# Forward pass of macaron transformer layers with attention and mixture of experts

A Trainium2 kernel in raw Bass, and a series of changes to it. Each change is traced through the code, then its result is given.

The kernel runs ten phases in turn: attention phases, routing, expert feed-forward phases and a final combine, passing rows between them through DRAM. In an attention phase every engine runs the same software pipeline over 16 sequences, with a short lead, so one iteration holds several blocks at different stages. PE writes PSUM, with the region `misc` reused many times per iteration; the scalar and vector engines read it back, Pool does small arithmetic and the row gathers and scatters, and the sync engine issues DMAs. An expert phase looks up each row block's expert in a table and runs transpose, up projection, activation, second transpose and down projection through two- and four-deep buffers. Within a phase, ordering between engines comes from counting semaphores, where `after(b)` gives the count due once block b is done.

## The inputs

The reference program's inputs, by name, type and shape:

~~~text
L0_attn_x: float32 [16, 256, 128]
L0_attn_W_qkv: float32 [384, 128]
L0_attn_W_o: float32 [128, 128]
L0_ffn_ln1_g: float32 [128]
L0_ffn_ln1_b: float32 [128]
L0_ffn_ln2_g: float32 [128]
L0_ffn_ln2_b: float32 [128]
L0_ffn_wq: float32 [128, 128]
L0_ffn_bq: float32 [128]
L0_ffn_wk: float32 [128, 128]
L0_ffn_bk: float32 [128]
L0_ffn_wv: float32 [128, 128]
L0_ffn_bv: float32 [128]
L0_ffn_wo: float32 [128, 128]
L0_ffn_bo: float32 [128]
L0_ffn_gate_w: float32 [128, 8]
L0_ffn_gate_b: float32 [8]
L0_ffn_w1: float32 [8, 128, 512]
L0_ffn_b1: float32 [8, 512]
L0_ffn_w2: float32 [8, 512, 128]
L0_ffn_b2: float32 [8, 128]
L1_attn_Wqkv: float32 [384, 128]
L1_attn_bqkv: float32 [384]
L1_attn_Wout: float32 [128, 128]
L1_attn_bout: float32 [128]
L1_ffn_gate_W: float32 [8, 128]
L1_ffn_w1_e: float32 [8, 128, 512]
L1_ffn_w3_e: float32 [8, 128, 512]
L1_ffn_w2_e: float32 [8, 512, 128]
L1_ffn_w1_s: float32 [8, 128, 64]
L1_ffn_w3_s: float32 [8, 128, 64]
L1_ffn_w2_s: float32 [8, 64, 128]
~~~

## The kernel

This version passes the check below. Parts that the changes do not touch are left out, as marked.

~~~python
from contextlib import ExitStack
import concourse.bass as bass
from concourse import mybir
F32 = mybir.dt.float32
BF16 = mybir.dt.bfloat16
I32 = mybir.dt.int32
U16 = mybir.dt.uint16
ALU = mybir.AluOpType
ACT = mybir.ActivationFunctionType
AX = mybir.AxisListType.X
P = 128
SEQS, SEQ, D = 16, 256, 128
TILES = SEQS * SEQ // P
HEADS, HD = 16, 8
PAIRS = HEADS // 2
SCALE = HD ** -0.5
EPS = 1e-5
EXPERTS, FF = 8, 512
CHUNKS = FF // P
GROUPS = 4
REGION = SEQS * SEQ + P
SPARE = EXPERTS * REGION
SHARED = SPARE + EXPERTS * P
SLOTS = SHARED + SEQS * SEQ
# ... lines 25 to 27 left out
PART_ROWS = 6 * HD
POS_ROW = 2 * PART_ROWS
MAX_ROW = POS_ROW + 12
SCORE_K = MAX_ROW + 2
SHARED_BLOCKS = (0, TILES)
BLOCKS = tuple(SHARED_BLOCKS[n] + (n + 1) * TILES + EXPERTS - 1 for n in range(2))
BIG = 1.0e30
DEEP = 3
LEAD = 7
BO, BV0, BVZ, BV1, BOUT, GATEB, REV, TRI8, REGB, FLOOR, NPAD = 0, 128, 256, 384, 512, 640, 648, 656, 720, 728, 730
MULT128 = 732
BLOCKNO = MULT128 + 32
CONSTS = BLOCKNO + 72
G1, B1, BQ0, BK0, G2, B2, BQ1, BK1 = range(8)
class Count:
    def __init__(self, sem, per, passed=None):
        self.sem, self.per, self.passed = sem, per, passed
    def after(self, b, k=None):
        return b * self.per + (self.per if k is None else k)
def begun(b):
    return not isinstance(b, int) or b >= 0
def stand_apart(eng, count, b):
    if not isinstance(b, int):
        eng.sem_inc(count.passed, 1)
# ... lines 52 to 67 left out
def allocate(nc, ctx, t):
    c = Chip()
    def sb(name, shape, dt):
        return ctx.enter_context(nc.sbuf_tensor(name, shape, dt))
# ... lines 72 to 94 left out
    c.ps = ctx.enter_context(nc.psum_tensor("ps", [P, 8, 512], F32))
    c.rows = nc.dram_tensor("rows", (SLOTS, D), F32).ap()
    c.outs = nc.dram_tensor("outs", (BLOCKS[1] * P, D), F32).ap()
    c.parts = nc.dram_tensor("parts", (DEEP, 2, 3, 2, HD, PAIRS * SEQ), BF16).ap()
# ... lines 99 to 102 left out
    c.weights = ctx.enter_context(nc.semaphore("weights"))
    return c
def load_phase(nc, c, t):
    with ExitStack() as ctx:
        def sb(name, shape, dt):
            return ctx.enter_context(nc.sbuf_tensor(name, shape, dt))
        loaded = ctx.enter_context(nc.semaphore("loaded"))
        zeroed = ctx.enter_context(nc.semaphore("zeroed"))
        split = ctx.enter_context(nc.semaphore("split"))
# ... lines 112 to 135 left out
        def _(dve):
# ... lines 137 to 153 left out
            for n, (dst, src) in enumerate(steps):
# ... lines 155 to 162 left out
                ins.then_inc(split, 1)
def run_pipeline(eng, body, last, lead=4):
    for i in range(lead):
        body(i, i % DEEP)
# ... lines 167 to 171 left out
def live(b):
    return not isinstance(b, int) or 0 <= b < SEQS
class Chain(Count):
    def begin(self):
        self.k = 0
# ... lines 177 to 180 left out
    def so_far(self, b):
        return self.after(b, self.k)
    def end(self):
        assert self.k == self.per, (self.sem, self.k, self.per)
class Phase:
    def __init__(self, nc, ctx, n):
# ... lines 187 to 189 left out
        self.passed = self.semaphore("waits_passed")
# ... lines 191 to 193 left out
    def semaphore(self, name):
        self.sems.append(self.nc.alloc_semaphore(f"{name}_{self.n}"))
        return self.sems[-1]
    def sb(self, name, shape, dt=F32):
        return self.ctx.enter_context(self.nc.sbuf_tensor(f"{name}_{self.n}", shape, dt))
    def count(self, name, per):
        return Count(self.semaphore(name), per, self.passed)
    def chain(self, name, per):
        return Chain(self.semaphore(name), per, self.passed)
def spread(ap, n, at):
    return ap.unsqueeze(at).broadcast_to([*ap.shape[:at], n, *ap.shape[at:]])
class Front:
# ... lines 206 to 225 left out
    def gather(self, nc, pool, b, r):
# ... lines 227 to 229 left out
        if begun(b - DEEP):
# ... lines 231 to 233 left out
            stand_apart(pool, self.y_landed, b - DEEP)
        nc.gpsimd.tensor_copy(self.idx[:, r, :, :], c.posn[:, bass.ds(b * 2, 2), :]).then_inc(self.idx_copied.sem, 1)
        pool.wait_ge(self.idx_copied.sem, self.idx_copied.after(b))
        stand_apart(pool, self.idx_copied, b)
# ... lines 238 to 246 left out
    def combine(self, nc, dve, b, r):
        if not live(b):
            return
        c, ch = self.c, self.stat_steps
        x = c.X[:, bass.ds(b * 2, 2), :]
        ch.begin()
        if self.terms:
            dve.wait_ge(self.y_landed.sem, self.y_landed.after(b))
        if self.terms == 1:
            ch.step(nc.vector.scalar_tensor_tensor(x, self.y[:, r, 0, :, :], 0.5, x, ALU.mult, ALU.add))
            dve.wait_ge(ch.sem, ch.so_far(b))
            stand_apart(dve, ch, b)
        if self.terms == 3:
            for k in range(2):
                for t in range(2):
                    xt = c.X[:, bass.ds(b * 2 + t, 1), :].rearrange("p a d -> p (a d)")
                    gate = c.gates[:, bass.ds(b * 2 + t, 1), k:k + 1].rearrange("p a d -> p (a d)")
                    ins = nc.vector.scalar_tensor_tensor(xt, self.y[:, r, k, t, :], gate, xt, ALU.mult, ALU.add)
                ch.step(ins)
                dve.wait_ge(ch.sem, ch.so_far(b))
            ch.step(nc.vector.scalar_tensor_tensor(x, self.y[:, r, 2, :, :], 0.25 / EXPERTS, x, ALU.mult, ALU.add))
            dve.wait_ge(ch.sem, ch.so_far(b))
            stand_apart(dve, ch, b)
        for t in range(2):
            ins = nc.vector.bn_stats(self.stats[:, t, :], c.X[:, bass.ds(b * 2 + t, 1), :].rearrange("p a d -> p (a d)"))
        ch.step(ins)
        dve.wait_ge(ch.sem, ch.so_far(b))
        stand_apart(dve, ch, b)
        for t in range(2):
            ins = nc.vector.bn_aggr(self.mv[:, t, :], self.stats[:, t, :])
        ch.step(ins)
        ch.end()
    def rsqrt(self, nc, pool, b):
# ... lines 280 to 299 left out
        ch.end()
    def normalise(self, nc, dve, b, out=None):
        if not live(b):
            return
        dve.wait_ge(self.rs_steps.sem, self.rs_steps.after(b))
        out = self.n if out is None else out
        for t in range(2):
            x = self.c.X[:, bass.ds(b * 2 + t, 1), :].rearrange("p a d -> p (a d)")
            mean = self.mv[:, t, 0:1]
            if self.twice:
                a = self.c.A[:, bass.ds(b * 2 + t, 1), :].rearrange("p a d -> p (a d)")
                ins = nc.vector.tensor_scalar(a, x, mean, self.rs[:, 1, t:t + 1], ALU.subtract, ALU.mult)
                if t:
                    ins.then_inc(self.a_ready.sem, 1)
        for t in range(2):
            x = self.c.X[:, bass.ds(b * 2 + t, 1), :].rearrange("p a d -> p (a d)")
            rs = self.rs[:, 6 if self.twice else 1, t:t + 1]
            ins = nc.vector.tensor_scalar(out[:, t, :], x, self.mv[:, t, 0:1], rs, ALU.subtract, ALU.mult)
        ins.then_inc(self.n_ready.sem, 1)
    def add_bo(self, nc, pool, b):
        if not self.twice or not live(b):
# ... lines 321 to 325 left out
class Route:
    def __init__(self, ph, c, layer):
        self.c, self.layer, self.k = c, layer, layer + 1
        E = EXPERTS
# ... lines 330 to 353 left out
    def moments(self, nc, dve, b, src):
        ch = self.stat_steps
        ch.begin()
        for t in range(2):
            ins = nc.vector.bn_stats(self.stats[:, t, :], src(t))
        ch.step(ins)
        dve.wait_ge(ch.sem, ch.so_far(b))
        stand_apart(dve, ch, b)
        for t in range(2):
            ins = nc.vector.bn_aggr(self.mv[:, t, :], self.stats[:, t, :])
        ch.step(ins)
        ch.end()
    def rsqrt(self, nc, pool, b):
# ... lines 367 to 377 left out
        ch.end()
    def normalise(self, nc, dve, b, r, src):
        if not live(b):
            return
        dve.wait_ge(self.rs_steps.sem, self.rs_steps.after(b))
        if begun(b - 1):
            dve.wait_ge(self.scattered.sem, self.scattered.after(b - 1))
            if self.layer:
                dve.wait_ge(self.shared_out.sem, self.shared_out.after(b - 1))
        for t in range(2):
            ins = nc.vector.tensor_scalar(self.rows[:, r, t, :], src(t), self.mv[:, t, 0:1], self.rs[:, 1, t:t + 1],
                                          ALU.subtract, ALU.mult)
        ins.then_inc(self.rows_ready.sem, 1)
    def transpose(self, nc, pe, b, r, bank):
        pe.wait_ge(self.rows_ready.sem, self.rows_ready.after(b))
        for t in range(2):
            ins = nc.tensor.transpose(bank[:, t * P:(t + 1) * P], self.rows[:, r, t, :], self.c.idf[:, :])
        ins.then_inc(self.hT_done.sem, 1)
# ... lines 396 to 447 left out
    def counts(self, nc, pe, b, bank):
# ... lines 449 to 453 left out
        nc.tensor.matmul(bank[:, 2 * E:3 * E], c.ones[:, :], m[:, 0, :], start=True, stop=False)
        nc.tensor.matmul(bank[:, 2 * E:3 * E], c.ones[:, :], m[:, 1, :], start=False, stop=True).then_inc(
            self.counted.sem, 1)
    def take_slots(self, nc, dve, b, bank):
# ... lines 458 to 484 left out
    def scatter(self, nc, pool, b, r):
# ... lines 486 to 490 left out
        if begun(b - 1):
            pool.wait_ge(self.scattered.sem, self.scattered.after(b - 1))
            stand_apart(pool, self.scattered, b - 1)
        nc.gpsimd.tensor_copy(self.idx[:, :, :], c.slots[:, bass.ds(b * 2, 2), :]).then_inc(self.idx_copied.sem, 1)
        pool.wait_ge(self.idx_copied.sem, self.idx_copied.after(b))
        stand_apart(pool, self.idx_copied, b)
# ... lines 497 to 509 left out
def attention_phase(nc, c, t, n, kind, terms, layer):
    with ExitStack() as ctx:
# ... lines 512 to 552 left out
        def keys(qt):
            return kind.keys[qt]
        @block.sync
        def _(sp):
# ... lines 557 to 563 left out
            def body(i, r):
                b, rb = i - 3, (r - 3) % DEEP
                if live(b):
                    sp.wait_ge(mT_taken.sem, mT_taken.after(b))
                    for par in range(2):
                        sp.dma_start(c.q[MAX_ROW + par:MAX_ROW + par + 1, rb, :, :],
# ... lines 570 to 600 left out
            def body(i, r):
                f.gather(nc, pool, i, r)
                if live(i - 1):
                    pool.wait_ge(qk_taken.sem, qk_taken.after(i - 1))
                    stand_apart(pool, qk_taken, i - 1)
                    split.begin()
                    split.step(nc.gpsimd.tensor_tensor(rest[:, 0, :, :], qk[:, :, :], part[:, 0, :, :], ALU.subtract))
                    split.step(nc.gpsimd.tensor_tensor(part[:, 1, :, :], qk[:, :, :], part[:, 0, :, :], ALU.subtract))
                    pool.wait_ge(split.sem, split.so_far(i - 1))
                    stand_apart(pool, split, i - 1)
                    split.step(nc.gpsimd.tensor_tensor(part[:, 2, :, :], rest[:, 0, :, :], part[:, 1, :, :],
                                                       ALU.subtract))
                    split.end()
                f.rsqrt(nc, pool, i)
                if rt:
                    rt.scatter(nc, pool, i - 5, (r - 5) % DEEP)
                f.add_bo(nc, pool, i)
                if rt:
                    rt.rsqrt(nc, pool, i - 4)
# ... lines 620 to 623 left out
        def _(act):
            def body(i, r):
                for u in range(8):
# ... lines 627 to 642 left out
                    if u == 0 and live(i - 1):
                        act.wait_ge(qk_done.sem, qk_done.after(i - 1))
                        if begun(i - 2):
                            act.wait_ge(split.sem, split.after(i - 2))
# ... lines 647 to 652 left out
                        else:
                            ins = nc.scalar.activation(qk[:, :, :], misc[:, :].rearrange("p (w q) -> p w q", w=2),
                                                       ACT.Copy)
                        ins.then_inc(qk_cut.sem, 1)
                        act.wait_ge(qk_cut.sem, qk_cut.after(i - 1))
                        nc.scalar.activation(part[:, 0, :, :], qk[:, :, :], ACT.Copy).then_inc(qk_taken.sem, 1)
                    if u == 1 and live(i - 3):
# ... lines 660 to 662 left out
                        nc.scalar.activation(mT[:, :], misc16[0:HEADS, 0:2 * P], ACT.Copy,
                                             scale=-1.0).then_inc(mT_taken.sem, 1)
                        if kind.band:
                            nc.scalar.activation(em[:, (r - 3) % DEEP, :, :, :], mb[:, :, :, :], ACT.Exp,
# ... lines 667 to 671 left out
                    if u == 6 and live(i - 4):
                        if begun(i - 4):
                            act.wait_ge(onT_done.sem, onT_done.after(i - 4))
                        nc.scalar.activation(onT[:, :], misc[:, 0:2 * P], ACT.Copy).then_inc(onT_taken.sem, 1)
                    if u == 7 and live(i):
                        act.wait_ge(nT_done.sem, nT_done.after(i))
                        if kind.full:
                            ins = nc.scalar.activation(nT[:, :], misc[:, 0:2 * P], ACT.Identity,
                                                       bias=c.col[:, B1:B1 + 1], scale=c.col[:, G1:G1 + 1])
                        else:
                            ins = nc.scalar.activation(nT[:, :], misc[:, 0:2 * P], ACT.Copy)
                        ins.then_inc(nT_taken.sem, 1)
            run_pipeline(act, body, SEQS + 4, LEAD)
        @block.vector
        def _(dve):
            def tile(b, k):
                if kind.full:
                    return a1[:, k, :]
                return c.X[:, bass.ds(b * 2 + k, 1), :].rearrange("p a d -> p (a d)")
            def divide_tile(b, rb, qt):
                dve.wait_ge(o_turned.sem, o_turned.after(b, qt + 1))
                turned = misc[:, :].rearrange("p (j g e) -> p j g e", j=4, g=GROUPS)
                denom = turned[:, :, :, HD]
                if qt == 0:
                    divide.begin()
                if kind.band:
                    dve.wait_ge(em_done.sem, em_done.after(b))
                    e = em[:, rb, qt, :, :].rearrange("p r (j h) -> p j h r", j=4)
                    for h in range(2):
                        ins = nc.vector.scalar_tensor_tensor(den[:, :, 2 * h:2 * h + 2], e[:, :, h, :],
                                                             c.bc[:, NPAD + qt:NPAD + qt + 1],
                                                             denom[:, :, 2 * h:2 * h + 2], ALU.mult, ALU.add)
                    divide.step(ins)
                    dve.wait_ge(divide.sem, divide.so_far(b))
                    denom = den[:, :, :]
                divide.step(nc.vector.reciprocal(rden[:, :, :], denom))
                dve.wait_ge(divide.sem, divide.so_far(b))
                divide.step(nc.vector.tensor_tensor(o[:, qt, :].rearrange("p (j g e) -> p j g e", j=4, g=GROUPS),
                                                    turned[:, :, :, 0:HD], spread(rden[:, :, :], HD, 3), ALU.mult))
                if qt == 1:
                    divide.end()
            def body(i, r):
                for s in range(16):
                    if s == 0:
                        if live(i - 3):
                            b = i - 3
                            dve.wait_ge(first_max.sem, first_max.after(b))
                            if kind.band and begun(b - 1):
                                dve.wait_ge(em_done.sem, em_done.after(b - 1))
                            max_steps.begin()
# ... lines 722 to 725 left out
                                    max_steps.step(ins)
                                dve.wait_ge(max_steps.sem, max_steps.so_far(b))
                            max_steps.step(nc.vector.tensor_copy(mb[:, :, :, :], m[:, :, :, :]))
                            max_steps.end()
                    if s == 6 and rt:
                        rt.choices(nc, dve, i - 5, misc)
                    if s == 8 and rt:
                        rt.take_slots(nc, dve, i - 5, misc)
                    if s == 9 and live(i - 1):
                        dve.wait_ge(v_done.sem, v_done.after(i - 1))
                        if begun(i - 1 - DEEP):
                            dve.wait_ge(pv_done.sem, pv_done.after(i - 1 - DEEP))
                        bv = {"full": BV0, "causal": BVZ, "band": BV1}[kind.name]
                        bias = c.bc[:, bv:bv + D].rearrange("p (h e) -> p h e", h=HEADS)
                        for k in range(2):
                            ins = nc.vector.tensor_tensor(
                                c.v[:, (r - 1) % DEEP, k, :, 0:HD],
                                misc[:, k * D:(k + 1) * D].rearrange("p (h e) -> p h e", h=HEADS), bias, ALU.add)
                        ins.then_inc(v_taken.sem, 1)
                    if s == 3:
                        f.combine(nc, dve, i, r)
                    if s == 11:
                        f.normalise(nc, dve, i)
                    if s in (10, 12) and live(i - 4):
                        divide_tile(i - 4, (r - 4) % DEEP, (s - 10) // 2)
                    if s == 14 and live(i - 4):
                        b = i - 4
                        dve.wait_ge(out_done.sem, out_done.after(b))
                        y = misc[:, 0:2 * D].rearrange("p (k d) -> p k d", k=2)
                        x = c.X[:, bass.ds(b * 2, 2), :]
                        add_steps.begin()
                        if kind.full:
                            dve.wait_ge(f.a_bo.sem, f.a_bo.after(b))
                            add_steps.step(nc.vector.tensor_tensor(a1[:, :, :], y, c.A[:, bass.ds(b * 2, 2), :], ALU.add))
                            dve.wait_ge(add_steps.sem, add_steps.so_far(b))
                            add_steps.step(nc.vector.scalar_tensor_tensor(x, a1[:, :, :], 0.5, x, ALU.mult, ALU.add))
                        else:
                            add_steps.step(nc.vector.tensor_tensor(x, y, x, ALU.add))
                            if kind.band:
                                dve.wait_ge(add_steps.sem, add_steps.so_far(b))
                                add_steps.step(nc.vector.tensor_tensor(x, x, spread(c.bc[:, BOUT:BOUT + D], 2, 1),
                                                                       ALU.add))
                        add_steps.end()
                        if rt:
                            dve.wait_ge(add_steps.sem, add_steps.so_far(b))
                            stand_apart(dve, add_steps, b)
                            rt.moments(nc, dve, b, lambda k: tile(b, k))
                    if s == 1 and rt:
                        rt.normalise(nc, dve, i - 5, (r - 5) % DEEP, lambda k: tile(i - 5, k))
                    b = i - 2
                    if live(b):
                        qt, u = s // 8, s % 8
                        count = keys(qt)[1]
                        dve.wait_ge(first_done.sem, first_done.after(b, s + 1))
                        if s == 0:
                            if begun(b - 1):
                                dve.wait_ge(max_steps.sem, max_steps.after(b - 1))
                        ins = nc.vector.reduce_max(m[:, qt, :, u],
                                                   first_ps[s % 2][:, 0:2 * count].rearrange("p (h k) -> p h k", h=2), AX)
                        ins.then_inc(first_max.sem, 1)
            run_pipeline(dve, body, SEQS + 4, LEAD)
        @block.tensor
        def _(pe):
            def score(out, lhsT, rhs, mask):
                nc_ins = nc.tensor.matmul(out, lhsT, rhs, start=True, stop=mask is None)
                if mask is not None:
                    at, cols_ = mask
                    nc_ins = nc.tensor.matmul(out[:, at[0]:at[1]], c.idb[:, :], cols_, start=False, stop=True)
                return nc_ins
            def first(b, rb, s):
                qt, u = s // 8, s % 8
                lo, count = keys(qt)
# ... lines 798 to 811 left out
            def second(b, rb, u):
# ... lines 813 to 828 left out
                ins.then_inc(second_done.sem, 1)
            def values(b, rb, j):
                pe.wait_ge(exp_done.sem, exp_done.after(b, 2 * j + 2))
                if j == 0:
                    pe.wait_ge(v_taken.sem, v_taken.after(b))
                    if begun(b - 1):
                        pe.wait_ge(pv_taken.sem, pv_taken.after(b - 1))
                if j == 2:
                    pe.wait_ge(pv_taken.sem, pv_taken.after(b, 1))
                for kt, lo, count, opens in kind.sums:
                    for g in range(GROUPS):
                        at = kind.at[kt] + lo - kind.queries[kt][0]
                        to = (j % 2) * SEQ + lo
                        ins = nc.tensor.matmul(pv_ps[32 * g:32 * g + 32, to:to + count],
                                               c.v[:, rb, kt, 4 * j + g, :],
                                               prob[:, (2 * j + g // 2) % 4, g % 2, at:at + count],
                                               start=opens, stop=not opens or kt == 1)
                ins.then_inc(pv_done.sem, 1)
            def body(i, r):
                for s in range(16):
                    u = s // 2
                    if s % 2 == 0:
                        b, unit = (i - 4, u + 5) if u < 3 else (i - 3, u - 3)
                        if live(b):
                            second(b, (r - 4 if u < 3 else r - 3) % DEEP, unit)
                    if live(i - 2):
                        first(i - 2, (r - 2) % DEEP, s)
                    if s in (3, 7, 11, 15):
                        b, j = (i - 4, 2 + s // 4) if s < 8 else (i - 3, s // 4 - 2)
                        if live(b):
                            values(b, (r - 4 if s < 8 else r - 3) % DEEP, j)
                    if s == 0 and live(i - 1):
                        pe.wait_ge(nT_taken.sem, nT_taken.after(i - 1))
                        for w in range(2):
                            ins = nc.tensor.matmul(misc[:, w * SEQ:(w + 1) * SEQ], c.wqkv[:, which, w * D:(w + 1) * D],
                                                   nT[:, :], start=True, stop=True)
                        ins.then_inc(qk_done.sem, 1)
                    if s == 2 and live(i - 3):
                        pe.wait_ge(max_steps.sem, max_steps.after(i - 3))
                        if live(i - 1):
                            pe.wait_ge(qk_cut.sem, qk_cut.after(i - 1))
                        elif live(i - 5):
                            pe.wait_ge(add_steps.sem, add_steps.after(i - 5, 1))
                        for qt in range(2):
                            ins = nc.tensor.transpose(misc16[0:HEADS, qt * P:(qt + 1) * P],
                                                      mb[:, qt, :, :].rearrange("p r u -> p (r u)"), c.idb[:, :])
                        ins.then_inc(mT_done.sem, 1)
                    if s == 3 and rt and live(i - 5):
                        if live(i - 3):
                            pe.wait_ge(mT_taken.sem, mT_taken.after(i - 3))
                        else:
                            pe.wait_ge(add_steps.sem, add_steps.after(i - 5, 1))
                        rt.transpose(nc, pe, i - 5, (r - 5) % DEEP, misc)
                    if s == 5 and rt and live(i - 5):
                        rt.logits(nc, pe, i - 5, misc)
                    if s == 7 and rt and live(i - 5):
                        rt.counts(nc, pe, i - 5, misc)
                    if s == 8 and live(i - 1):
                        if rt and live(i - 5):
                            pe.wait_ge(rt.slots.sem, rt.slots.after(i - 5, 2))
                        elif live(i - 3):
                            pe.wait_ge(mT_taken.sem, mT_taken.after(i - 3))
                        else:
                            pe.wait_ge(qk_cut.sem, qk_cut.after(i - 1))
                        for k in range(2):
                            ins = nc.tensor.matmul(misc[:, k * D:(k + 1) * D], nT[:, k * P:(k + 1) * P],
                                                   c.wqkv[:, which, 2 * D:3 * D], start=True, stop=True)
                        ins.then_inc(v_done.sem, 1)
                    if s in (9, 11) and live(i - 4):
                        qt = (s - 9) // 2
                        if begun(i - 4):
                            pe.wait_ge(pv_taken.sem, pv_taken.after(i - 4))
                        if qt == 1:
                            pe.wait_ge(divide.sem, divide.after(i - 4, divide.per // 2))
                        elif live(i - 1):
                            pe.wait_ge(v_taken.sem, v_taken.after(i - 1))
                        elif rt and live(i - 5):
                            pe.wait_ge(rt.slots.sem, rt.slots.after(i - 5, 2))
                        elif live(i - 3):
                            pe.wait_ge(mT_taken.sem, mT_taken.after(i - 3))
                        else:
                            pe.wait_ge(add_steps.sem, add_steps.after(i - 5, 1))
                        for j in range(4):
                            ins = nc.tensor.transpose(misc[:, j * P:(j + 1) * P], oT[:, j, qt * P:(qt + 1) * P],
                                                      c.idf[:, :])
                        ins.then_inc(o_turned.sem, 1)
                    if s == 12 and live(i - 4):
                        pe.wait_ge(divide.sem, divide.after(i - 4))
                        for k in range(2):
                            ins = nc.tensor.transpose(misc[:, k * P:(k + 1) * P], o[:, k, :], c.idf[:, :])
                        ins.then_inc(onT_done.sem, 1)
                    if s == 13 and live(i - 4):
                        pe.wait_ge(onT_taken.sem, onT_taken.after(i - 4))
                        for k in range(2):
                            ins = nc.tensor.matmul(misc[:, k * D:(k + 1) * D], onT[:, k * P:(k + 1) * P],
                                                   c.wo[:, which, :], start=True, stop=True)
                        ins.then_inc(out_done.sem, 1)
                    if s == 15 and live(i):
                        pe.wait_ge(f.n_ready.sem, f.n_ready.after(i))
                        if live(i - 4):
                            pe.wait_ge(add_steps.sem, add_steps.after(i - 4, 1))
                        elif live(i - 1):
                            pe.wait_ge(v_taken.sem, v_taken.after(i - 1))
                        for k in range(2):
                            ins = nc.tensor.transpose(misc[:, k * P:(k + 1) * P], f.n[:, k, :], c.idf[:, :])
                        ins.then_inc(nT_done.sem, 1)
            run_pipeline(pe, body, SEQS + 4, LEAD)
def route_phase(nc, c, t, n):
# ... lines 937 to 945 left out
            def body(i, r):
                rt.scatter_shared(nc, sp, i - 2, (r - 2) % DEEP)
# ... lines 948 to 951 left out
            def body(i, r):
                f.rsqrt(nc, pool, i - 1)
                f.gather(nc, pool, i, r)
                rt.scatter(nc, pool, i - 3, (r - 3) % DEEP)
# ... lines 956 to 959 left out
            def body(i, r):
                rt.take_slots(nc, dve, i - 3, count_ps)
                rt.choices(nc, dve, i - 2, logit_ps)
                b, rb = i - 1, (r - 1) % DEEP
                if live(b):
                    dve.wait_ge(f.rs_steps.sem, f.rs_steps.after(b))
                    if begun(b - DEEP):
                        dve.wait_ge(rt.scattered.sem, rt.scattered.after(b - DEEP))
                        dve.wait_ge(rt.shared_out.sem, rt.shared_out.after(b - DEEP))
                    for k in range(2):
                        x = c.X[:, bass.ds(b * 2 + k, 1), :].rearrange("p a d -> p (a d)")
                        ins = nc.vector.tensor_scalar(rt.rows[:, rb, k, :], x, f.mv[:, k, 0:1], f.rs[:, 1, k:k + 1],
                                                      ALU.subtract, ALU.mult)
                    ins.then_inc(rt.rows_ready.sem, 1)
                f.combine(nc, dve, i, r)
# ... lines 975 to 977 left out
            def body(i, r):
                rt.gate_exp(nc, act, i - 3)
                rt.take_hT(nc, act, i - 2, hT_ps)
# ... lines 981 to 983 left out
            def body(i, r):
                if live(i - 3):
                    rt.counts(nc, pe, i - 3, count_ps)
                if live(i - 2):
                    rt.transpose(nc, pe, i - 2, (r - 2) % DEEP, hT_ps)
                    rt.logits(nc, pe, i - 2, logit_ps)
            run_pipeline(pe, body, SEQS + 2, LEAD)
def moe_phase(nc, c, t, n, layer):
    E = EXPERTS
# ... lines 993 to 995 left out
    with ExitStack() as ctx:
# ... lines 997 to 1025 left out
        block = ctx.enter_context(nc.Block())
        def alive(b):
            return not isinstance(b, int) or 0 <= b < blocks
        lead = 6
        turns = (blocks - 2 - lead) // 4
        def pipeline(eng, body):
            for k in range(-2, lead):
                body(0, k)
            with eng.Fori(0, turns) as turn:
                for k in range(lead, lead + 4):
                    body(turn, k)
            for k in range(lead + 4 * turns, blocks + 1):
                body(0, k)
        def moved(counts, turn, k):
            return counts[k % 4].sem, counts[k % 4].after(turn + k // 4)
        def table_entry(eng, which, b, top):
            return eng.value_load(c.table[0:1, which, bass.ds(b, 1)], min_val=0, max_val=top)
        @block.vector
        def _(dve):
            table.begin()
            def step(ins):
                table.step(ins)
                dve.wait_ge(table.sem, table.so_far(0))
            def bc(at, k):
                return c.bc[:, at:at + k]
# ... lines 1051 to 1082 left out
            table.end()
            def body(turn, k):
                i = turn * 4 + k
                if alive(i):
                    dve.wait_ge(h_turned.sem, h_turned.after(i))
                    nc.vector.tensor_copy(hidT[:, k % 2, :], hT_ps[k % 2]).then_inc(h_taken.sem, 1)
                if alive(i - 1):
                    if begun(i - 1):
                        dve.wait_ge(down_done.sem, down_done.after(i - 1))
                    if k - 5 >= 0:
                        dve.wait_ge(*moved(y_out, turn, k - 5))
                    nc.vector.tensor_copy(y[:, (k - 1) % 4, :], y_ps[:, 0:D]).then_inc(y_taken.sem, 1)
                if layer and alive(i + 1):
                    dve.wait_ge(act_done.sem, act_done.after(i + 1))
                    nc.vector.tensor_tensor(hid[:, (k + 1) % 2, :], sg[:, (k + 1) % 2, :], up_ps[(k + 1) % 2][1],
                                            ALU.mult).then_inc(hid_done.sem, 1)
            pipeline(dve, body)
        @block.scalar
        def _(act):
            def body(turn, k):
                i = turn * 4 + k
                if alive(i + 1):
                    act.wait_ge(up_done.sem, up_done.after(i + 1))
                    if layer:
                        ins = nc.scalar.activation(sg[:, (k + 1) % 2, :], up_ps[(k + 1) % 2][0], ACT.Silu)
                    else:
                        if begun(i - 1):
                            act.wait_ge(h_turned.sem, h_turned.after(i - 1))
                        ins = nc.scalar.activation(hid[:, (k + 1) % 2, :], up_ps[(k + 1) % 2][0], ACT.Relu)
                    ins.then_inc(act_done.sem, 1)
                if alive(i + 2):
                    act.wait_ge(x_turned.sem, x_turned.after(i + 2))
                    if layer:
                        ins = nc.scalar.activation(xT[:, k % 2, :], xT_ps[:, 0:P], ACT.Copy)
                    else:
                        ins = nc.scalar.activation(xT[:, k % 2, :], xT_ps[:, 0:P], ACT.Identity,
                                                   bias=c.col[:, B2:B2 + 1], scale=c.col[:, G2:G2 + 1])
                    ins.then_inc(x_taken.sem, 1)
            pipeline(act, body)
        @block.sync
        def _(sp):
            sp.wait_ge(table_ready.sem, table_ready.after(0))
            for e in range(E):
                at = sp.value_load(c.padrow[0:1, e:e + 1], min_val=0, max_val=SPARE - P)
                sp.dma_start(c.rows[bass.ds(at, P), :], c.zero[:, :]).then_inc(padded.sem, 16)
            sp.wait_ge(padded.sem, padded.after(0))
            def load(turn, k):
                at = table_entry(sp, 0, turn * 4 + k, SLOTS - P)
                sp.dma_start(x_in[:, k % 4, :], c.rows[bass.ds(at, P), :]).then_inc(x_landed[k % 4].sem, 16)
            for k in range(3):
                load(0, k)
            def body(turn, k):
                i = turn * 4 + k
                if alive(i + 5):
                    sp.wait_ge(x_turned.sem, x_turned.after(i + 1))
                    load(turn, k + 5)
                if alive(i - 1):
                    if begun(i - 1):
                        sp.wait_ge(y_taken.sem, y_taken.after(i - 1))
                    sp.dma_start(c.outs[bass.ds((i - 1) * P, P), :], y[:, (k - 1) % 4, :]).then_inc(y_out[(k - 1) % 4].sem, 16)
            pipeline(sp, body)
            for b in range(blocks - 4, blocks):
                sp.wait_ge(*moved(y_out, 0, b))
        @block.tensor
        def _(pe):
            hidden = hid_done if layer else act_done
            pe.wait_ge(c.weights, 16 * (layer + 1))
            pe.wait_ge(table_ready.sem, table_ready.after(0))
            def body(turn, k):
                i = turn * 4 + k
                if alive(i + 1):
                    e = table_entry(pe, 1, i + 1, E - 1 + layer)
                    pe.wait_ge(x_taken.sem, x_taken.after(i + 1))
                    if begun(i - 1):
                        pe.wait_ge(hidden.sem, hidden.after(i - 1))
                    for w in range(ups):
                        ins = nc.tensor.matmul(up_ps[(k + 1) % 2][w], xT[:, (k + 1) % 2, :],
                                               c.w[:, bass.ds(e * stride + w * FF, FF)], start=True, stop=bool(layer))
                        if not layer:
                            ins = nc.tensor.matmul(up_ps[(k + 1) % 2][w], c.three[:, :],
                                                   c.b0[:, bass.ds(e * B0, FF)], start=False, stop=True)
                    ins.then_inc(up_done.sem, 1)
                if alive(i):
                    pe.wait_ge(hidden.sem, hidden.after(i))
                    if begun(i - 2):
                        pe.wait_ge(h_taken.sem, h_taken.after(i - 2))
                    for f in range(CHUNKS):
                        ins = nc.tensor.transpose(hT_ps[k % 2][:, f * P:(f + 1) * P],
                                                  hid[:, k % 2, f * P:(f + 1) * P], c.idf[:, :])
                    ins.then_inc(h_turned.sem, 1)
                if alive(i - 1):
                    e = table_entry(pe, 1, i - 1, E - 1 + layer)
                    if begun(i - 1):
                        pe.wait_ge(h_taken.sem, h_taken.after(i - 1))
                    if begun(i - 2):
                        pe.wait_ge(y_taken.sem, y_taken.after(i - 2))
                    for f in range(CHUNKS):
                        ins = nc.tensor.matmul(y_ps[:, 0:D], hidT[:, (k - 1) % 2, f * P:(f + 1) * P],
                                               c.w[:, bass.ds(e * stride + (ups * FF + f * D), D)], start=f == 0,
                                               stop=bool(layer) and f == CHUNKS - 1)
                    if not layer:
                        ins = nc.tensor.matmul(y_ps[:, 0:D], c.three[:, :], c.b0[:, bass.ds(e * B0 + FF, D)],
                                               start=False, stop=True)
                    ins.then_inc(down_done.sem, 1)
                if alive(i + 2):
                    pe.wait_ge(*moved(x_landed, turn, k + 2))
                    pe.wait_ge(x_taken.sem, x_taken.after(i + 1))
                    nc.tensor.transpose(xT_ps[:, 0:P], x_in[:, (k + 2) % 4, :], c.idf[:, :]).then_inc(x_turned.sem, 1)
            pipeline(pe, body)
def final_phase(nc, c, t, n):
    with ExitStack() as ctx:
        ph = Phase(nc, ctx, n)
        f = Front(ph, c, 3, False, False)
        stored = ph.count("stored", 16)
        block = ctx.enter_context(nc.Block())
        @block.gpsimd
        def _(pool):
            for b in range(SEQS):
                if b:
                    pool.wait_ge(f.y_landed.sem, f.y_landed.after(b - 1))
                f.gather(nc, pool, b, b % DEEP)
        @block.vector
        def _(dve):
            for b in range(SEQS):
                f.combine(nc, dve, b, b % DEEP)
        @block.sync
        def _(sp):
            for b in range(SEQS):
                sp.wait_ge(f.stat_steps.sem, f.stat_steps.after(b, 3))
                sp.dma_start(t["out"].rearrange("(n p) d -> p n d", p=P)[:, 2 * b:2 * b + 2, :],
                             c.X[:, 2 * b:2 * b + 2, :]).then_inc(stored.sem, 16)
            if begun(SEQS - 1):
                sp.wait_ge(stored.sem, stored.after(SEQS - 1))
def macaron(nc, t, stop=99):
    with ExitStack() as ctx:
        c = allocate(nc, ctx, t)
        load_phase(nc, c, t)
        phases = [lambda n: attention_phase(nc, c, t, n, Kind("full"), 0, 0),
                  lambda n: moe_phase(nc, c, t, n, 0),
                  lambda n: attention_phase(nc, c, t, n, Kind("causal"), 1, None),
                  lambda n: attention_phase(nc, c, t, n, Kind("full"), 0, 0),
                  lambda n: moe_phase(nc, c, t, n, 0),
                  lambda n: route_phase(nc, c, t, n),
                  lambda n: moe_phase(nc, c, t, n, 1),
                  lambda n: attention_phase(nc, c, t, n, Kind("band"), 3, 1),
                  lambda n: moe_phase(nc, c, t, n, 1),
                  lambda n: final_phase(nc, c, t, n)]
        for n, phase in enumerate(phases[:stop]):
            phase(n)
def lay_out(inputs):
# ... lines 1233 to 1237 left out
    def over_partitions(*rows):
        return np.ascontiguousarray(np.broadcast_to(np.concatenate(rows)[None, :], (P, sum(len(r) for r in rows))))
    turn = np.arange(D).reshape(PAIRS, 2, HD).transpose(1, 2, 0).reshape(D)
    def qkv(wq, wk, wv):
        return np.concatenate([wq[:, turn], wk[:, turn], wv], axis=1)
    l0, l1 = i["L0_attn_W_qkv"].T, i["L1_attn_Wqkv"].T
    wqkv = np.stack([qkv(i["L0_ffn_wq"], i["L0_ffn_wk"], i["L0_ffn_wv"]),
                     qkv(l0[:, 0:D], l0[:, D:2 * D], l0[:, 2 * D:]),
                     qkv(l1[:, 0:D], l1[:, D:2 * D], l1[:, 2 * D:])], axis=1)
# ... lines 1247 to 1302 left out
def kernel(**inputs):
# ... lines 1304 to 1307 left out
    t = {k: nc.dram_tensor(f"in_{k}", v.shape, mybir.dt.from_np(v.dtype), kind="ExternalInput").ap()
         for k, v in arrays.items()}
    t["out"] = nc.dram_tensor("out_x", (SEQS * SEQ, D), F32, kind="ExternalOutput").ap()
# ... lines 1311 to 1314 left out
~~~

## The check

Each version is built for the chip and then run in the instruction-level simulator with its race detector on. The run must end, and the outputs must be finite and agree with the reference within bounds. A version can fail by a data race (a PSUM bank conflict among them), a semaphore race, a deadlock, NaN or inf, wrong values, a read of memory that it has not written, or a refusal by the build. The simulator fills memory that was never written with NaN and refuses most reads of bytes that still belong to an earlier tile.

## Change 1, to the kernel above

~~~diff
--- before.py
+++ after.py
@@ -770,8 +770,8 @@
                             dve.wait_ge(add_steps.sem, add_steps.so_far(b))
                             stand_apart(dve, add_steps, b)
                             rt.moments(nc, dve, b, lambda k: tile(b, k))
-                    if s == 1 and rt:
-                        rt.normalise(nc, dve, i - 5, (r - 5) % DEEP, lambda k: tile(i - 5, k))
+                    if s == 15 and rt:
+                        rt.normalise(nc, dve, i - 4, (r - 4) % DEEP, lambda k: tile(i - 4, k))
                     b = i - 2
                     if live(b):
                         qt, u = s // 8, s % 8
~~~

The change moves rt.normalise from s == 1, one iteration after its block's rt.moments, to s == 15 of the iteration that runs those moments. Two things are to be checked: whether the rs_steps, scattered and shared_out counts it awaits can be reached without any later vector step, and whether the rt.rows slot it writes has been read by all users of its previous block.

At s == 15 of iteration i the call handles block i - 4 and waits for `rs_steps` of i - 4 and for `scattered`, with layer 1 also `shared_out`, of i - 5. Pool's body i calls `f.rsqrt` for i, `rt.scatter` for i - 5, `f.add_bo` for i and `rt.rsqrt` for i - 4, in that order. On the vector queue these draw on `f.combine` at s == 3, `rt.take_slots` at s == 8, `f.normalise` at s == 11 and `rt.moments` at s == 14. The shared rows of i - 5 were written one iteration earlier. Every vector producer stands before s == 15.

Slot (i - 4) % 3 last held block i - 7. `scatter` waits for its predecessor's count, so `scattered` of i - 5 covers i - 7. Block i - 4 has no rows yet, so `shared_out` counts only blocks through i - 5. PE's `rt.transpose` of i - 7 ran in iteration i - 2. At s == 14 DVE awaited `out_done` from PE's s == 13 matmul of iteration i, and the Trainium skill's TensorE page states that matmuls complete in program order. The slot is free.

Verdict: it passes the check.

Result: the version passed the check.

## Change 2, on top of change 1

This one passes the check and is taken as given; some later changes start from it.

~~~diff
--- before.py
+++ after.py
@@ -744,7 +744,7 @@
                         ins.then_inc(v_taken.sem, 1)
                     if s == 3:
                         f.combine(nc, dve, i, r)
-                    if s == 11:
+                    if s == 5:
                         f.normalise(nc, dve, i)
                     if s in (10, 12) and live(i - 4):
                         divide_tile(i - 4, (r - 4) % DEEP, (s - 10) // 2)
@@ -1148,10 +1148,21 @@
             hidden = hid_done if layer else act_done
             pe.wait_ge(c.weights, 16 * (layer + 1))
             pe.wait_ge(table_ready.sem, table_ready.after(0))
+            expert = {}
+            def look_up(turn, first, count):
+                _, values = nc.values_load_multi_w_load_instructions(
+                    c.table[0:1, 1, bass.ds(turn * 4 + first, count)], engines=[mybir.EngineType.PE],
+                    min_val=0, max_val=E - 1 + layer, skip_runtime_bounds_check_because="the table holds experts only")
+                for k in range(count):
+                    expert[first + k] = values[k]
             def body(turn, k):
                 i = turn * 4 + k
+                if k == -2:
+                    look_up(0, 0, lead + 1)
+                if k in (lead, lead + 4 * turns):
+                    look_up(turn, k - 1, 6)
                 if alive(i + 1):
-                    e = table_entry(pe, 1, i + 1, E - 1 + layer)
+                    e = expert[k + 1]
                     pe.wait_ge(x_taken.sem, x_taken.after(i + 1))
                     if begun(i - 1):
                         pe.wait_ge(hidden.sem, hidden.after(i - 1))
@@ -1162,6 +1173,10 @@
                             ins = nc.tensor.matmul(up_ps[(k + 1) % 2][w], c.three[:, :],
                                                    c.b0[:, bass.ds(e * B0, FF)], start=False, stop=True)
                     ins.then_inc(up_done.sem, 1)
+                if alive(i + 2):
+                    pe.wait_ge(*moved(x_landed, turn, k + 2))
+                    pe.wait_ge(x_taken.sem, x_taken.after(i + 1))
+                    nc.tensor.transpose(xT_ps[:, 0:P], x_in[:, (k + 2) % 4, :], c.idf[:, :]).then_inc(x_turned.sem, 1)
                 if alive(i):
                     pe.wait_ge(hidden.sem, hidden.after(i))
                     if begun(i - 2):
@@ -1171,7 +1186,7 @@
                                                   hid[:, k % 2, f * P:(f + 1) * P], c.idf[:, :])
                     ins.then_inc(h_turned.sem, 1)
                 if alive(i - 1):
-                    e = table_entry(pe, 1, i - 1, E - 1 + layer)
+                    e = expert[k - 1]
                     if begun(i - 1):
                         pe.wait_ge(h_taken.sem, h_taken.after(i - 1))
                     if begun(i - 2):
@@ -1184,10 +1199,6 @@
                         ins = nc.tensor.matmul(y_ps[:, 0:D], c.three[:, :], c.b0[:, bass.ds(e * B0 + FF, D)],
                                                start=False, stop=True)
                     ins.then_inc(down_done.sem, 1)
-                if alive(i + 2):
-                    pe.wait_ge(*moved(x_landed, turn, k + 2))
-                    pe.wait_ge(x_taken.sem, x_taken.after(i + 1))
-                    nc.tensor.transpose(xT_ps[:, 0:P], x_in[:, (k + 2) % 4, :], c.idf[:, :]).then_inc(x_turned.sem, 1)
             pipeline(pe, body)
 def final_phase(nc, c, t, n):
     with ExitStack() as ctx:
~~~

## Change 3, on top of change 2

~~~diff
--- before.py
+++ after.py
@@ -744,7 +744,7 @@
                         ins.then_inc(v_taken.sem, 1)
                     if s == 3:
                         f.combine(nc, dve, i, r)
-                    if s == 5:
+                    if s == 11:
                         f.normalise(nc, dve, i)
                     if s in (10, 12) and live(i - 4):
                         divide_tile(i - 4, (r - 4) % DEEP, (s - 10) // 2)
@@ -770,8 +770,8 @@
                             dve.wait_ge(add_steps.sem, add_steps.so_far(b))
                             stand_apart(dve, add_steps, b)
                             rt.moments(nc, dve, b, lambda k: tile(b, k))
-                    if s == 15 and rt:
-                        rt.normalise(nc, dve, i - 4, (r - 4) % DEEP, lambda k: tile(i - 4, k))
+                    if s == 1 and rt:
+                        rt.normalise(nc, dve, i - 5, (r - 5) % DEEP, lambda k: tile(i - 5, k))
                     b = i - 2
                     if live(b):
                         qt, u = s // 8, s % 8
@@ -1186,7 +1186,7 @@
                                                   hid[:, k % 2, f * P:(f + 1) * P], c.idf[:, :])
                     ins.then_inc(h_turned.sem, 1)
                 if alive(i - 1):
-                    e = expert[k - 1]
+                    e = table_entry(pe, 1, i - 1, E - 1 + layer)
                     if begun(i - 1):
                         pe.wait_ge(h_taken.sem, h_taken.after(i - 1))
                     if begun(i - 2):
@@ -1199,6 +1199,10 @@
                         ins = nc.tensor.matmul(y_ps[:, 0:D], c.three[:, :], c.b0[:, bass.ds(e * B0 + FF, D)],
                                                start=False, stop=True)
                     ins.then_inc(down_done.sem, 1)
+                if alive(i + 2):
+                    pe.wait_ge(*moved(x_landed, turn, k + 2))
+                    pe.wait_ge(x_taken.sem, x_taken.after(i + 1))
+                    nc.tensor.transpose(xT_ps[:, 0:P], x_in[:, (k + 2) % 4, :], c.idf[:, :]).then_inc(x_turned.sem, 1)
             pipeline(pe, body)
 def final_phase(nc, c, t, n):
     with ExitStack() as ctx:
~~~

The change returns both normalise calls to s == 11 and s == 1, reads the down projection's expert with table_entry, and adds an x_in transpose at the end of PE's body. Two things are to be checked: whether x_turned rises per block by the amount its waiters assume, and whether every write of xT_ps is ordered against the scalar engine's read of it.

In the version it starts from, PE's body already holds one `if alive(i + 2):` block, before the hidden transposes, which transposes `x_in` into `xT_ps` and raises `x_turned` by 1. The diff adds a second such block and leaves the first. `x_turned` therefore rises by 2 per block, while the scalar engine's `x_turned.after(i + 2)` and the sync engine's `x_turned.after(i + 1)` count one.

At k = -2, `alive(i)`, `alive(i + 1)` and `alive(i - 1)` are false, so the two transposes of block 0 follow each other on PE. The second waits for `x_taken.after(i + 1)` with i + 1 = -1, which is a count of 0 and holds nothing back. The scalar engine is released by the first transpose, at `x_turned` 1, and reads `xT_ps[:, 0:P]`. Nothing orders that read against the second write of the same bank and quadrants, which the Trainium skill's PSUM page lists as a collision.

The doubled count also frees `x_in` slots too early for `load`, but the first load that it frees early is that of block 4. The first expert phase races at block 0.

Verdict: it fails with a data race.

Result: the version failed with a data race.

~~~text
PsumBankConflict: PSUM bank conflict (core 0): Activation READ(ps) and the earlier PE WRITE(ps) both use PSUM bank 0, partitions 0-31, and nothing orders them: the earlier instruction is PE instruction #2002 and engine Activation is only synchronized with PE instructions through #2001. Two engines may not access one 2048-byte PSUM bank within the same 32-partition quadrant at the same time, reads included and whether or not their bytes overlap (here partitions 0-127 on PE and 0-127 on Activation): the bank is one single-ported RAM per partition and the hardware does not arbitrate. On trn2 the NEFF runs to completion and NRT reports TRAINIUM_NC_ERROR_TYPE_PSUM_COLLISION (NRT_EXEC_COMPLETED_WITH_ERR, code 1004), a colliding read can return corrupted data and a colliding Activation or DVE write is mostly dropped; measured for every pairing of a PE write, an Activation read or write and a DVE read or write in one block, clean across quadrants and across banks. Order the two with a semaphore wait, or put them on different banks. (neuron-cc's scheduler fences such pairs, in a pass concourse does not run; Tile serializes the accesses to each PSUM bank.)
[cut]
~~~

## Change 4, on top of change 2

~~~diff
--- before.py
+++ after.py
@@ -744,7 +744,7 @@
                         ins.then_inc(v_taken.sem, 1)
                     if s == 3:
                         f.combine(nc, dve, i, r)
-                    if s == 5:
+                    if s == 11:
                         f.normalise(nc, dve, i)
                     if s in (10, 12) and live(i - 4):
                         divide_tile(i - 4, (r - 4) % DEEP, (s - 10) // 2)
@@ -770,8 +770,8 @@
                             dve.wait_ge(add_steps.sem, add_steps.so_far(b))
                             stand_apart(dve, add_steps, b)
                             rt.moments(nc, dve, b, lambda k: tile(b, k))
-                    if s == 15 and rt:
-                        rt.normalise(nc, dve, i - 4, (r - 4) % DEEP, lambda k: tile(i - 4, k))
+                    if s == 1 and rt:
+                        rt.normalise(nc, dve, i - 5, (r - 5) % DEEP, lambda k: tile(i - 5, k))
                     b = i - 2
                     if live(b):
                         qt, u = s // 8, s % 8
~~~

The change returns f.normalise to s == 11 and rt.normalise to s == 1 of the following iteration, leaving the expert phase as it was. Two things are to be checked: whether a1, rt.mv and rt.rs still hold block i - 5 when rt.normalise reads them, and whether f.n is overwritten only after PE has transposed the previous block.

`rt.normalise` for block i - 5 now runs at s == 1 of iteration i. For the full kind, `a1` and `rt.mv` were written for i - 5 at s == 14 of iteration i - 1, and their next writers, the add and `rt.moments` for i - 4, stand at s == 14 of iteration i, later on the same vector queue. For the band kind `tile` reads block i - 5's own slice of `c.X`. The wait on `rs_steps.after(b)` covers Pool's `rt.rsqrt` for i - 5. The next `rt.rsqrt`, for i - 4, works from the moments of s == 14. All three operands still hold i - 5.

PE transposes `f.n` of block i - 1 at s == 15 of iteration i - 1. In iteration i PE issues the value matmuls at s == 8, and the last raises `v_done`. DVE runs `dve.wait_ge(v_done.sem, v_done.after(i - 1))` at s == 9, ahead of `f.normalise` at s == 11. The Trainium skill's TensorE page states that matmuls complete in program order, so the earlier transposes have finished reading. For i = 0 there is no previous block. `f.n` is overwritten only after its last read.

Verdict: it passes the check.

Result: the version passed the check.

## Change 5, to the kernel above

~~~diff
--- before.py
+++ after.py
@@ -858,23 +858,36 @@
                         if live(b):
                             values(b, (r - 4 if s < 8 else r - 3) % DEEP, j)
                     if s == 0 and live(i - 1):
-                        pe.wait_ge(nT_taken.sem, nT_taken.after(i - 1))
-                        for w in range(2):
-                            ins = nc.tensor.matmul(misc[:, w * SEQ:(w + 1) * SEQ], c.wqkv[:, which, w * D:(w + 1) * D],
-                                                   nT[:, :], start=True, stop=True)
-                        ins.then_inc(qk_done.sem, 1)
-                    if s == 2 and live(i - 3):
+                        pe.wait_ge(f.n_ready.sem, f.n_ready.after(i - 1))
+                        if live(i - 5):
+                            pe.wait_ge(add_steps.sem, add_steps.after(i - 5, 1))
+                        elif live(i - 2):
+                            pe.wait_ge(v_taken.sem, v_taken.after(i - 2))
+                        for k in range(2):
+                            ins = nc.tensor.transpose(misc[:, k * P:(k + 1) * P], f.n[:, k, :], c.idf[:, :])
+                        ins.then_inc(nT_done.sem, 1)
+                    if s == 1 and live(i - 3):
                         pe.wait_ge(max_steps.sem, max_steps.after(i - 3))
                         if live(i - 1):
-                            pe.wait_ge(qk_cut.sem, qk_cut.after(i - 1))
+                            pe.wait_ge(nT_taken.sem, nT_taken.after(i - 1))
                         elif live(i - 5):
                             pe.wait_ge(add_steps.sem, add_steps.after(i - 5, 1))
                         for qt in range(2):
                             ins = nc.tensor.transpose(misc16[0:HEADS, qt * P:(qt + 1) * P],
                                                       mb[:, qt, :, :].rearrange("p r u -> p (r u)"), c.idb[:, :])
                         ins.then_inc(mT_done.sem, 1)
+                    if s == 2 and live(i - 1):
+                        pe.wait_ge(nT_taken.sem, nT_taken.after(i - 1))
+                        if live(i - 3):
+                            pe.wait_ge(mT_taken.sem, mT_taken.after(i - 3))
+                        for w in range(2):
+                            ins = nc.tensor.matmul(misc[:, w * SEQ:(w + 1) * SEQ], c.wqkv[:, which, w * D:(w + 1) * D],
+                                                   nT[:, :], start=True, stop=True)
+                        ins.then_inc(qk_done.sem, 1)
                     if s == 3 and rt and live(i - 5):
-                        if live(i - 3):
+                        if live(i - 1):
+                            pe.wait_ge(qk_cut.sem, qk_cut.after(i - 1))
+                        elif live(i - 3):
                             pe.wait_ge(mT_taken.sem, mT_taken.after(i - 3))
                         else:
                             pe.wait_ge(add_steps.sem, add_steps.after(i - 5, 1))
~~~

The change puts a PE transpose of f.n at s == 0 of the next iteration and moves the mb transpose to s == 1 and the query-key matmuls to s == 2, with new waits. Two things are to be checked: whether the scalar engine's program order can satisfy PE's waits on nT_taken and mT_taken, and whether misc has been read for qk before the s == 8 matmuls overwrite it.

At u == 0 the scalar engine waits for `qk_done.after(i - 1)`, and only at u == 1 does it raise `mT_taken`. PE's new s == 2 step waits for `mT_taken.after(i - 3)` before the matmuls that raise `qk_done`. From i = 3, when both blocks are live, each waits for the other. The waits on `nT_taken` ask for a step of the previous iteration's u == 7 and close no circle.

At s == 8 with i = 3 the wait is `mT_taken.after(i - 3)`, which the scalar engine raises at u == 1, after its wait on `qk_cut` at u == 0, so it covers the qk read of `misc`. The circle is a fault, but it is not met first.

The transposes at `if s == 15 and live(i):` remain. In iteration 0 they write `misc` and raise `nT_done` to 1, releasing the scalar engine's u == 7 read. At s == 0 of iteration 1 PE needs only `n_ready` of block 0, since blocks -4 and -1 are not live. It writes `misc` again and raises `nT_done` to 2. Nothing orders that write against the read of the same bank: a collision at i = 1.

Verdict: it fails with a data race.

Result: the version failed with a data race.

~~~text
PsumBankConflict: PSUM bank conflict (core 0): Activation READ(ps) and the earlier PE WRITE(ps) both use PSUM bank 7, partitions 0-31, and nothing orders them: the earlier instruction is PE instruction #4 and engine Activation is only synchronized with PE instructions through #2. Two engines may not access one 2048-byte PSUM bank within the same 32-partition quadrant at the same time, reads included and whether or not their bytes overlap (here partitions 0-127 on PE and 0-127 on Activation): the bank is one single-ported RAM per partition and the hardware does not arbitrate. On trn2 the NEFF runs to completion and NRT reports TRAINIUM_NC_ERROR_TYPE_PSUM_COLLISION (NRT_EXEC_COMPLETED_WITH_ERR, code 1004), a colliding read can return corrupted data and a colliding Activation or DVE write is mostly dropped; measured for every pairing of a PE write, an Activation read or write and a DVE read or write in one block, clean across quadrants and across banks. Order the two with a semaphore wait, or put them on different banks. (neuron-cc's scheduler fences such pairs, in a pass concourse does not run; Tile serializes the accesses to each PSUM bank.)
[cut]
~~~
